# A change to a kernel

A Trainium2 kernel in raw Bass. Each change is traced through the code before it is run; then its result is given, and at the end why.

## The inputs

From the reference program:

~~~python
kernel_name = 'mk_sandwich_d2_jaxref_r8_917bb6'
~~~

The reference program's inputs, by name, type and shape:

~~~text
L0_attn_x: float32 [2, 1024, 256]
L0_attn_wq_codes: float32 [256, 2048]
L0_attn_wq_scales: float32 [8, 2048]
L0_attn_bq: float32 [2048]
L0_attn_wk_codes: float32 [256, 2048]
L0_attn_wk_scales: float32 [8, 2048]
L0_attn_bk: float32 [2048]
L0_attn_wv_codes: float32 [256, 2048]
L0_attn_wv_scales: float32 [8, 2048]
L0_attn_bv: float32 [2048]
L0_attn_wo_codes: float32 [2048, 256]
L0_attn_wo_scales: float32 [64, 256]
L0_attn_bo: float32 [256]
L0_ffn_gate_w: float32 [704, 256]
L0_ffn_up_w: float32 [704, 256]
L0_ffn_down_w: float32 [256, 704]
L0_ffn_gate_s: float32 [704]
L0_ffn_up_s: float32 [704]
L0_ffn_down_s: float32 [256]
L1_attn_w_attn: float32 [256, 768]
L1_attn_b_attn: float32 [768]
L1_attn_w_proj: float32 [256, 256]
L1_attn_b_proj: float32 [256]
L1_ffn_gate_w: float32 [16, 256]
L1_ffn_Wg: float32 [16, 256, 128]
L1_ffn_Wu: float32 [16, 256, 128]
L1_ffn_Wd: float32 [16, 128, 256]
L1_ffn_sWg: float32 [256, 256]
L1_ffn_sWu: float32 [256, 256]
L1_ffn_sWd: float32 [256, 256]
~~~

## The kernel

This version passes the check below. Parts that the changes do not touch are left out, as marked.

~~~python
import itertools
from contextlib import ExitStack
import concourse.bass as bass
from concourse import mybir
F32 = mybir.dt.float32
F32R = mybir.dt.float32r
F16 = mybir.dt.float16
BF16 = mybir.dt.bfloat16
ALU = mybir.AluOpType
ACT = mybir.ActivationFunctionType
AX = mybir.AxisListType
P = 128
BATCH, SEQ, C = 2, 1024, 256
TOK = BATCH * SEQ
TT = TOK // P
KC = C // P
NB = 512
GT = NB // P
EPS = 1e-5
H0, D0 = 16, 128
FP4_BLOCK = 32
# ... lines 22 to 30 left out
    def __init__(self, sem, base=0):
        self.sem, self.base, self.n = sem, base, 0
# ... lines 33 to 35 left out
    def wait(self, eng):
        eng.wait_ge(self.sem, self.base + self.n)
    def step(self, eng, ins):
        self.inc(ins)
        self.wait(eng)
class Core:
    pass
class Stage:
    def __init__(self, nc, ctx, name):
        self.nc, self.ctx, self.name = nc, ctx, name
    def sb(self, n, shape, dt=F32):
        return self.ctx.enter_context(self.nc.sbuf_tensor(f"{self.name}_{n}", shape, dt))
    def halves(self, n, shape):
        return [self.sb(f"{n}_{h}", shape, F32R) for h in ("hi", "lo")]
    def sem(self, n):
        return self.ctx.enter_context(self.nc.semaphore(f"{self.name}_{n}"))
def three_passes(nc, out, stationary, moving, start=True, stop=True):
    for n, (s, m) in enumerate(PASSES):
        ins = nc.tensor.matmul(out, stationary[s], moving[m], start=start and n == 0,
                               stop=stop and n == len(PASSES) - 1)
# ... lines 56 to 58 left out
        ins = three_passes(nc, out, stationary(kt), moving(kt), start=kt == 0, stop=kt == KC - 1)
# ... lines 60 to 87 left out
class Norm:
    groups = TT // GT
# ... lines 90 to 92 left out
        self.ahead, self.meanwhile = ahead, nothing
        self.done = dict(gpsimd=ahead, scalar=ahead, vector=ahead)
        self.scalings = 0
        self.lag = 0 if x is None else 2
        st = Stage(nc, ctx, name)
        small, at = {}, 0
# ... lines 99 to 105 left out
        self.loaded = [st.sem(f"loaded{g}") for g in range(self.groups if x is None else 2 * int(load))]
# ... lines 107 to 111 left out
            self.turned, self.hi_done, self.lo_done = (st.sem(n) for n in ("turned", "hi_done", "lo_done"))
# ... lines 113 to 117 left out
    def tiles(self, g):
        return range(g * GT, (g + 1) * GT)
    def part(self, a, g):
        return a[:, g * GT:(g + 1) * GT, :]
    def load_x(self, sp, g):
        rows = self.k.x_dram.rearrange("(g t p) c -> g p t c", t=GT, p=P)
        sp.dma_start(self.part(self.k.acc if self.x is None else self.x, g), rows[g]).then_inc(self.loaded[g if self.x is None else int(g == self.groups - 1)], 16)
# ... lines 125 to 139 left out
        cols = slice(g * GT, (g + 1) * GT)
# ... lines 141 to 149 left out
    def scale_x(self, pool, g):
        if self.out is None:
            self.scale_and_offset(pool, g, self.x_stats, self.x_ready)
# ... lines 153 to 164 left out
        tiles = list(self.tiles(g))
        for part in parts:
# ... lines 167 to 206 left out
    def stats_x(self, dve, g):
        if self.out is None:
            if self.x is not None:
                dve.wait_ge(self.x_final, g + 1)
            self.statistics(dve, self.k.acc if self.x is None else self.x, g, self.x_stats)
    def add_up(self, dve, g):
        self.add(dve, g)
        self.stats_x(dve, g)
# ... lines 215 to 231 left out
    def normalise_x(self, act, g):
        if self.out is None:
            act.wait_ge(self.x_ready, g + 1)
            self.normalise(self.k.acc if self.x is None else self.x, g, self.x_normed)
# ... lines 236 to 251 left out
    def take_lo(self, dve, g, banks, kts=range(KC)):
        dve.wait_ge(self.hi_done, g * KC + kts[-1] + 1)
        cols = slice(kts[0], kts[-1] + 1)
# ... lines 255 to 281 left out
    def vector(self, dve):
# ... lines 283 to 285 left out
        for g in range(self.done["vector"], self.groups):
            self.early_vector(dve, g)
        for g in self.last_groups():
            self.add_up(dve, g)
        if self.out is None:
# ... lines 291 to 297 stand in the diff
BATCH_GROUPS = TT // GT // BATCH
# ... lines 299 to 305 stand in the diff
    SQ = 32
    NSQ = P // SQ
    STORES, SLOTS = 4, 8
    WEIGH_AT, KEEP_AT, OUT_AT = 7, 11, (13, 15)
    TAIL = GROUPS * GT - GT + OUT_AT[1] + 1
    V_AT, V_FIRST = {13: (1, 0), 15: (1, 1), 1: (0, 2), 3: (0, 3)}, {0: 0, 1: 1, 2: 2, 3: 3}
    SPLIT_V, SPLIT_V_FIRST = {0: (0, 0), 4: (0, 1), 8: (1, 0), 9: (1, 1)}, {3: (0, 0), 5: (0, 1), 8: (1, 0), 9: (1, 1)}
    TURN_AT, TAKE_AT = {1: QG, 4: QG + 1}, {2: QG, 5: QG + 1}
# ... lines 314 to 320 stand in the diff
    def there(m, i, per_pass):
        return not isinstance(m, int) or 0 <= m * per_pass + i < passes * per_pass
    def wait(eng, sem, m, per_pass, count):
        value = m * per_pass + count
        if not isinstance(value, int) or value > 0:
            eng.wait_ge(sem, value)
# ... lines 327 to 339 left out
        for part in range(2):
# ... lines 341 to 345 left out
        for kind, unit, per_pass in (("qk", qk_unit(slot), QK), ("out", out_unit(slot), OUTS), ("v", v_unit(m, slot), V)):
# ... lines 347 to 366 left out
        at = ring_place(m, kind, unit) - 2
# ... lines 368 to 370 left out
        return earlier, number - (m if isinstance(m, int) else 1) * per_pass_of[earlier]
# ... lines 372 to 382 stand in the diff
        wo = st.halves("wo", [P, HP, C])
        q = st.halves("q", [P, HP, SEQ])
        key = st.halves("key", [P, HP, SEQ])
# ... lines 386 to 392 stand in the diff
        neg_max = st.sb("neg_max", [P, 2])
        total = st.sb("total", [P, half_tiles])
        over_total = st.sb("over_total", [P, half_tiles])
        spill = nc.dram_tensor(f"{name}_spill", (SLOTS, P, SEQ), F32, kind="Internal").ap()
        own_sems = []
        def sem(n):
# ... lines 399 to 405 stand in the diff
        qk_full, qk_hi_done, qk_done = (sem(n) for n in ("qk_full", "qk_hi_done", "qk_done"))
        v_full, v_taken, v_hi_done, v_done = (sem(n) for n in ("v_full", "v_taken", "v_hi_done", "v_done"))
        score_full, max_ready, exp_done, turned = (sem(n) for n in ("score_full", "max_ready", "exp_done", "turned"))
# ... lines 409 to 419 left out
        def qk_part(m, unit):
            half, head, u = unit // 8, unit // 4 % 2, unit % 4
            which = u // 2 if isinstance(m, int) and m == 0 and unit < 4 else 1 - u // 2
            return half % BATCH, head, which, u % 2
        def probT_part(part, kt):
            group, j = part // GT, part % GT
            hi, lo = probT_hi[:, j, :, :, kt % 2, :], probT_lo[:, group % 2, :, :, kt, :]
            return [a.rearrange("p a t n -> p t a n") for a in (hi, lo)]
        def part_pair(part):
            group, j = part // GT, part % GT
            lo = probT_lo[:, group % 2, :, :, 2 * j:2 * j + 2, :].rearrange("p a t k n -> p (a t) (k n)")
            return probT_hi[:, j, :, :, :, :].rearrange("p a t k n -> p (a t) (k n)"), lo
        by_dve = lambda m, part: isinstance(m, int) and m == passes - 1 and part in (PARTS - 3, PARTS - 1)
        def split_lo(engine, part, done):
            hi, lo = part_pair(part)
# ... lines 435 to 443 left out
        last = lambda m: isinstance(m, int) and m == passes - 1
        first = lambda m: isinstance(m, int) and m == 0
# ... lines 446 to 452 left out
        def v_piece(piece):
            head, p = piece // 2 % 2, piece % 2
# ... lines 455 to 502 stand in the diff
                    wait(sp, fetched[tile // GT % 2], m, 16 * TILES // 2, 16 * GT * (tile // GT // 2))
                sp.wait_ge(turned, group * GT + (tile % GT + 1))
                sp.dma_start(spill[tile % SLOTS], turned_prob[:, tile % 2, :]).then_inc(stored[tile % STORES], 16)
            def fetch(m, tile):
                group = m * GROUPS + tile // GT
                if tile % GT == 0:
                    wait(sp, weighed, group - 1, GT, 0)
# ... lines 510 to 560 stand in the diff
            norm.prepare(pool)
            nc.gpsimd.memset(scale_row[:], scale).then_inc(scale_set, 1)
# ... lines 563 to 604 stand in the diff
                        wait(pool, qk_done, m, QK, 8 + 4 * (head + 1))
                        hi, lo = (by_row(h[:, 0:2, :, head_cols(head)]) for h in w)
                        nc.gpsimd.tensor_tensor(lo, by_row(qk_codes[:, :, :, head_cols(head)]), f32(hi), ALU.subtract)
                        nc.gpsimd.tensor_scalar(bias_qk[:, head:head + 1], bias_in[:, head:head + 1], scale, 1.0, ALU.mult, ALU.mult)
                        nc.gpsimd.tensor_scalar(bias_qk[:, HP + head:HP + head + 1], bias_in[:, HP + head:HP + head + 1],
                                                1.0, 1.0, ALU.mult, ALU.mult).then_inc(wqk_ready, 1)
# ... lines 611 to 623 stand in the diff
                to, cols = v_piece(piece)
                nc.gpsimd.tensor_tensor(v[1][:, to, cols], v_whole[:, to, cols], f32(v[0][:, to, cols]),
                                        ALU.subtract).then_inc(v_done, 1)
# ... lines 627 to 649 left out
        def _(pe):
# ... lines 651 to 655 left out
            def project_qk(m, unit):
                b, head, which, c = qk_part(m, unit)
                cols = head_cols(head)
# ... lines 659 to 721 left out
            def slot(m, at):
                if there(m, at + 1, TILES):
                    score(m, at + 1)
                if first(m) and at in TURN_AT:
# ... lines 726 to 728 left out
                    norm.turn(pe, g, turn_banks(g)).then_inc(norm.turned, 1)
                for kind, unit in uses_of(m, at):
                    (project_qk if kind == "qk" else project_v if kind == "v" else output)(m, unit)
                if there(m, at - WEIGH_AT, PARTS):
                    weigh(m, at - WEIGH_AT)
# ... lines 734 to 743 stand in the diff
                project_qk(0, c)
            pe.wait_ge(first_w, 2)
            for c in range(QG):
# ... lines 747 to 749 left out
        def _(act):
            def take_qk(m, unit):
                b, head, which, c = qk_part(m, unit)
                wait(act, qk_full, m, QK, unit + 1)
                to = (q, key)[which][0][:, head, c * NB:(c + 1) * NB]
                nc.scalar.activation(to, ring_bank(m, "qk", unit), ACT.Identity,
                                     bias=bias_qk[:, which * HP + head:which * HP + head + 1]).then_inc(qk_hi_done, 1)
            def exp(m, tile):
                wait(act, max_ready, m, TILES, tile + 1)
                wait(act, turned, m, TILES, tile - 1)
                by_key = scores(tile).rearrange("p a (n b) -> p b (a n)", b=NSQ)
                nc.scalar.activation(prob[:, tile % 2, :].rearrange("p (b n) -> p b n", b=NSQ), by_key, ACT.Exp,
                                     bias=neg_max[:, tile % 2:tile % 2 + 1],
                                     accum_out=total[:, tile % half_tiles:tile % half_tiles + 1]).then_inc(exp_done, 1)
            def probT_take(m, part):
# ... lines 765 to 768 left out
                hi, lo = part_pair(part)
                nc.scalar.activation(hi, f32(lo), ACT.Copy).then_inc(hi_done, 1)
            def keep_o(m, group):
                wait(act, weighed, m, PARTS, (group + 1) * GT)
                wait(act, out_full, m, OUTS, 2 * group)
                nc.scalar.activation(o[0][:], o_bank(group), ACT.Copy).then_inc(o_hi_done, 1)
            def v_hi(m, piece):
# ... lines 776 to 778 left out
                to, cols = v_piece(piece)
                nc.scalar.activation(v[0][:, to, cols], v_whole[:, to, cols], ACT.Copy).then_inc(v_hi_done, 1)
            def weights(m, at):
                if not last(m):
                    if at in QK_HI:
                        head = QK_HI[at]
                        wait(act, multiplied, m, 4, 2 if head == 0 else 3)
                        wait(act, qk_full, m, QK, 8 + 4 * (head + 1))
                        nc.scalar.activation(by_row(w[0][:, 0:2, :, head_cols(head)]), by_row(qk_codes[:, :, :, head_cols(head)]),
                                             ACT.Copy).then_inc(w_hi_done, 1)
# ... lines 789 to 800 stand in the diff
                    probT_take(m, part)
                if (at - KEEP_AT) % GT == 0 and there(m, (at - KEEP_AT) // GT, GROUPS):
                    keep_o(m, (at - KEEP_AT) // GT)
                if first(m) and at in TAKE_AT:
                    g = TAKE_AT[at]
                    act.wait_ge(norm.turned, g + 1)
                    norm.take_hi(act, g, turn_banks(g))
                unit = qk_unit(at)
                if unit is not None and there(m, unit, QK):
# ... lines 810 to 815 stand in the diff
                if at < TILES:
                    weights(m, at)
                if last(m):
# ... lines 819 to 825 left out
                    if at in TAKE_X:
                        g = TAKE_X[at]
                        act.wait_ge(after.turned, g + 1)
                        after.take_hi(act, g, last_turn_banks(g))
            for g in range(QG):
# ... lines 831 to 853 stand in the diff
                hi, lo = (h[:, head, c * NB:(c + 1) * NB] for h in (q, key)[which])
                nc.vector.scalar_tensor_tensor(
                    out=lo, in0=ring_bank(m, "qk", unit),
                    scalar=bias_qk[:, which * HP + head:which * HP + head + 1],
                    in1=f32(hi), op0=ALU.add, op1=ALU.subtract).then_inc(qk_done, 1)
            def take_v(m, unit):
# ... lines 860 to 863 left out
                nc.vector.tensor_tensor(
                    v_whole[:, 2 * n:2 * n + 2, :], ring_bank(m, "v", unit).rearrange("p (t d) -> p t d", t=2),
                    bias_v[:].unsqueeze(1).broadcast_to([P, 2, HP * D0]), ALU.add).then_inc(v_taken, 1)
# ... lines 867 to 877 left out
            def invert(m, group):
                cols = slice(group % GT * GT, (group % GT + 1) * GT)
                nc.vector.reciprocal(over_total[:, cols], total[:, cols]).then_inc(inverted, 1)
            def add_up(m, unit):
                group, part = unit // 2, unit % 2
                b, c = group // GT % BATCH, group % QG
                if part == 0:
                    wait(dve, inverted, m, GROUPS, group + 1)
                wait(dve, out_full, m, OUTS, unit + 1)
                bank = ring_bank(m, "out", unit)
                for j in range(2):
                    t = part * 2 + j
                    to, at = k.acc[:, b * ST + c * GT + t, :], group % GT * GT + t
                    add = nc.vector.scalar_tensor_tensor(out=to, in0=bank[:, j * C:(j + 1) * C], scalar=over_total[:, at:at + 1],
                                                         in1=to, op0=ALU.mult, op1=ALU.add)
                add.then_inc(added, 1)
            def slot(m, at):
# ... lines 895 to 901 left out
                    o_lo(m, (at - KEEP_AT) // GT)
# ... lines 903 to 908 stand in the diff
                part = at + 1 - WEIGH_AT
                if there(m, part, PARTS) and by_dve(m, part):
                    dve.wait_ge(hi_done, (passes - 1) * PARTS + part + 1)
                    split_lo(nc.vector, part, lo_done_dve)
                if last(m):
                    if at in STATS_ACC:
                        g = STATS_ACC[at]
                        dve.wait_ge(added, (passes - 1) * OUTS + (6 if g == 0 else 8))
# ... lines 917 to 919 left out
                    if at == SCALE_MLP:
                        mlp.scale_first(dve, first_scaled)
                    if at in TAKE_X:
                        after.take_lo(dve, TAKE_X[at], last_turn_banks(TAKE_X[at]))
# ... lines 924 to 938 stand in the diff
def f32(ap):
    return ap.bitcast(F32)
class Mlp0:
    def __init__(self, nc, ctx, k, w_dram, scales_dram, out_scale):
        st = Stage(nc, ctx, "mlp0_in")
        self.nc, self.k, self.w_dram, self.scales_dram, self.out_scale = nc, k, w_dram, scales_dram, out_scale
        self.cols_up, self.cols_down = KC * IM, 2 * KC * IM
        self.cols = self.cols_down + C
        lent = k.x[:, TT - GT:, :].rearrange("p t n -> p (t n)")
        self.first_part, self.first_row = lent[:, 0:self.cols], lent[:, self.cols:self.cols + C]
        self.scales = st.sb("scales", [P, 2, N_FFN0])
        self.second_part = k.x[:, TT - 2 * GT:TT - GT, :].rearrange("p t n -> p (t n)")[:, 0:self.cols]
        self.first_halves = [k.xT[half][:, 0, SEQ:SEQ + self.cols] for half in range(2)]
        self.landed = [st.sem(f"landed{n}") for n in range(4)]
    def load_first(self, sp):
        sp.dma_start(self.first_part, self.w_dram[0]).then_inc(self.landed[0], 16)
        sp.dma_start(self.first_row, self.out_scale.partition_broadcast(P)).then_inc(self.landed[0], 16)
        sp.dma_start(self.scales[:], self.scales_dram.rearrange("s p n -> p s n")).then_inc(self.landed[0], 16)
    def load_second(self, sp):
        sp.dma_start(self.second_part, self.w_dram[1]).then_inc(self.landed[1], 16)
# ... lines 959 to 976 left out
        scales = self.scales
        cols_up, cols_down, cols = self.cols_up, self.cols_down, self.cols
# ... lines 979 to 996 left out
            staged, row = st.sb("staged", [P, N_FFN0 - 1, cols]), st.sb("row", [P, C])
# ... lines 998 to 1170 left out
                    nc.vector.scalar_tensor_tensor(out=hidden[:, s % 2, :], in0=slot(("step", s))[:, 1, :],
                                                   scalar=scales[:, 1, part_of(s):part_of(s) + 1], in1=gate_act[:, s % 2, :],
                                                   op0=ALU.mult, op1=ALU.mult).then_inc(prod_done, 1)
# ... lines 1174 to 1203 left out
        st = Stage(nc, ctx, "moe")
        self.nc, self.k, self.w_dram, self.router_dram, self.norm, self.final = nc, k, w_dram, router_dram, norm, final
# ... lines 1206 to 1210 left out
        self.steps = [(e, c, v) for v, (e, of) in enumerate(visits) for c in of]
# ... lines 1212 to 1217 left out
        self.cols = self.cols_down + C
# ... lines 1219 to 1224 left out
        self.landed = [st.sem(f"landed{x}") for x in range(self.STAGED)]
        self.w_hi_done, self.w_ready, self.router_landed, self.own, self.r_ready = (
            st.sem(x) for x in ("w_hi_done", "w_ready", "router_landed", "own", "r_ready"))
# ... lines 1228 to 1234 left out
        self.staged, self.w, self.gate_act, self.hidden, self.hid = staged, w, gate_act, hidden, hid
# ... lines 1236 to 1255 left out
        for bank, first, full in ((0, 0, self.gate_full), (1, self.cols_up, self.up_full)):
# ... lines 1257 to 1311 left out
        tiles = slice(b * TT // BATCH, (b + 1) * TT // BATCH)
# ... lines 1313 to 1335 left out
        hi, lo = (self.half_of(half, v, slice(0, self.cols)) for half in range(2))
# ... lines 1337 to 1363 left out
    def add_up(self, dve, p):
        e, c, v = self.steps[p]
        for j in range(GT):
            if j % 2 == 0:
                dve.wait_ge(self.down_full, 2 * p + j // 2 + 1)
            t = c * GT + j
            by, acc = self.weigh[:, e * TT + t:e * TT + t + 1], self.k.acc[:, t, :]
            if e == 0:
                ins = self.nc.vector.tensor_scalar(acc, self.down_tile(j), by, None, ALU.mult)
            else:
                ins = self.nc.vector.scalar_tensor_tensor(out=acc, in0=self.down_tile(j), scalar=by, in1=acc,
                                                          op0=ALU.mult, op1=ALU.add)
            if j % 2:
                ins.then_inc(self.acc_done, 1)
    def tiles(self, b):
        return slice(b * TT // BATCH, (b + 1) * TT // BATCH)
    def find_best(self, dve, b):
        dve.wait_ge(self.score_ready, b + 1)
        tiles = self.tiles(b)
# ... lines 1383 to 1386 left out
        tiles = self.tiles(b)
# ... lines 1388 to 1390 left out
        nc, link, tiles = self.nc, self.link, self.tiles(b)
# ... lines 1392 to 1423 left out
HG = 4
HEAD_ROWS = P // HG
ROWS = 64
# ... lines 1427 to 1429 left out
def attention1_stage(nc, k, name, ins, mlp, previous, before, after, moe):
    passes = H1 // HG
# ... lines 1432 to 1478 left out
    ROUTER_AT, LOGITS_AT, SIGMOID_AT, BEST_AT, WEIGH_AT = 84, range(TOTAL - 8, TOTAL - 4), TOTAL - 2, TOTAL - 1, TOTAL + 1
# ... lines 1480 to 1498 left out
    for step, job in in_order:
# ... lines 1500 to 1507 left out
        has.update((bank, job) for bank in banks)
# ... lines 1509 to 1544 left out
        st = Stage(nc, ctx, name)
# ... lines 1546 to 1549 left out
        bias_in, bias = st.sb("bias_in", [P, 1]), st.sb("bias", [P, 1])
        to_stack = st.sb("to_stack", [P, 2 * 2 * pairs, P], F32R)
        one, ones_key = st.sb("one", [P, 1]), st.sb("ones_key", [P, pairs])
# ... lines 1553 to 1556 left out
        qk = st.halves("qk", [P, chunks, NB])
# ... lines 1558 to 1560 left out
        consts, wv_landed, landed, w_free, w_ready, split = (
            st.sem(n) for n in ("consts", "wv_landed", "landed", "w_free", "w_ready", "split"))
        prepared, wv_ready, wp_ready, one_set = (
            st.sem(n) for n in ("prepared", "wv_ready", "wp_ready", "one_set"))
# ... lines 1565 to 1567 left out
        rows = lambda h: slice(h % 2 * ROWS, (h % 2 + 1) * ROWS)
        chunk = lambda c: slice(c * NB, (c + 1) * NB)
        batch_of = lambda half: half // passes
        flat = lambda a: a.rearrange("p a b -> p (a b)")
        main_places = lambda: [(first_use[g] + n, job) for g in sorted(first_use) for n, job in enumerate(jobs(g))]
        shift_uses = [early_use["shift", 0, 0]] + [use for use, job in main_places() if job[0] == "shift"]
        def load_weights(sp, half):
            m = half % passes
            sp.dma_start(w_in[:], ins["w_attn"][m:m + 1].squeeze(0)).then_inc(landed, 16)
            sp.dma_start(bias_in[:], ins["b_qk"][m:m + 1].squeeze(0)).then_inc(landed, 16)
# ... lines 1578 to 1801 left out
        moe.lend(staged=[rows_of(v_all)[:, n * moe.cols:(n + 1) * moe.cols] for n in range(moe.STAGED)],
                 w=[[of[0][n][:, 0:moe.cols] for n in range(2)] for of in (q, key)],
                 gate_act=[v[0][:].rearrange("p a b c -> p (a b c)")[:, chunk(n)] for n in range(2)],
                 hidden=[moe_hidden[:, n, :] for n in range(2)], hid=[[x[:, n, :] for n in range(2)] for x in qk],
                 slots=((0, 1), (2, MAX_BANKS + RING)),
                 down=[bank_of(last_turn + 2 + n) for n in range(2)], aux=[bank_of(last_turn + n) for n in range(2)])
# ... lines 1808 to 1825 left out
            def next_weights(half):
                if half < HALVES:
                    sp.wait_ge(w_free, half)
                    load_weights(sp, half)
# ... lines 1830 to 1878 left out
            def step(g):
                if 0 <= g + AHEAD < TOTAL:
                    hide_later(g + AHEAD)
                half, r = g // QUADS, g % QUADS
                if r == 9 and 0 <= half + 1 < HALVES:
                    take_v(half + 1)
                if r == 1 and 0 <= half + 2 < HALVES:
                    split_weights(pool, half + 2)
                if g < TOTAL and r in Y_AT and 0 <= half - Y_AT[r][0]:
                    make_y(half - Y_AT[r][0], Y_AT[r][1])
                for kind, of, c, n in jobs(g):
                    if kind == "sums":
                        pool.wait_ge(inverted, of * chunks + c + 1)
                        if of or c:
                            pool.wait_ge(y_split, splits(of, c - 1) if c else splits(of - 1, chunks - 1))
                        nc.gpsimd.tensor_tensor(wide[:], over_sum[:].unsqueeze(2).broadcast_to([P, GT * HG, HEAD_ROWS]),
                                                own_rows[:, of % 2, :].unsqueeze(1).broadcast_to([P, GT * HG, HEAD_ROWS]), ALU.mult).then_inc(widened, 1)
                for norm, pieces in ((before, X_PIECES), (after, NORM_PIECES)):
                    what, group, part = pieces.get(g, (None, 0, 0))
                    if (what, part) == ("acc", 2):
                        norm.scale_acc(pool, group)
                    if (what, part) == ("x", 2):
                        norm.scale_x(pool, group)
                if g in SPLIT_AT:
                    moe.split_lo(pool, SPLIT_AT.index(g))
                if g == TOTAL - 1:
                    moe.hidden_lo(pool, 0)
                if g >= TOTAL:
                    moe.gpsimd(pool, g - TOTAL)
                if g in LAST_Y:
                    make_y(HALVES - 1, chunks - 1, (LAST_Y.index(g),))
# ... lines 1910 to 2141 left out
            def step(g):
                if 0 <= g + LEAD < TOTAL:
                    half, n = (g + LEAD) // QUADS, (g + LEAD) % QUADS
                    fill = half * HALF_FILLS + fills_before[n]
                    for h in range(unit_fills(units[n])):
                        take_max(dve, half, n, fill, h, max_bank(fill + h))
                small(g)
                if g in X_PIECES:
                    before.piece(dve, *X_PIECES[g])
                if g in NORM_PIECES:
                    if g == min(NORM_PIECES):
                        wait_misc_read(dve, batch_done)
                    after.piece(dve, *NORM_PIECES[g])
                if g == ROUTER_AT:
                    moe.prepare(dve)
                if g == TOTAL - 2:
                    moe.product(dve, 0)
                if g == BEST_AT:
                    moe.find_best(dve, 0)
                    moe.take_best(dve, 0)
                if g == WEIGH_AT:
                    moe.weigh_best(dve, 0)
                if g >= TOTAL:
                    if g == TOTAL:
                        wait_misc_read(dve, last_outs["out", HALVES - 1, 0, 1])
                    if g == TOTAL + LAST_OUT:
                        wait_misc_read(dve, last_outs["out", HALVES - 1, chunks - 1, 1])
                    moe.vector(dve, g - TOTAL)
# ... lines 2170 to 2174 left out
def build(nc, ins, out):
    with ExitStack() as ctx:
        k = Core()
        def sb(n, s, d=F32):
            return ctx.enter_context(nc.sbuf_tensor(n, s, d))
        k.x_dram = ins["x"]
        k.acc = sb("acc_sb", [P, TT, C])
        k.xT = [sb(f"xT_{h}", [P, KC, TOK], F32R) for h in ("hi", "lo")]
# ... lines 2183 to 2186 left out
        room = sb("room_sb", [P, sum(Norm.sizes.values())])[:]
# ... lines 2188 to 2196 left out
def kernel(**inputs):
# ... lines 2198 to 2201 left out
    l0 = {n[len("L0_attn_"):]: a for n, a in given.items() if n.startswith("L0_attn_")}
    def chunks(gate, up, down):
        cut = [a.reshape(KC, P, -1, IM).transpose(2, 1, 0, 3).reshape(-1, P, KC * IM) for a in (gate, up)]
        return np.concatenate([*cut, down.reshape(-1, IM, C)], axis=2)
# ... lines 2206 to 2216 stand in the diff
    arrays["down_s"] = given["L0_ffn_down_s"]
    w_attn, b_attn = given["L1_attn_w_attn"], given["L1_attn_b_attn"]
    passes = H1 // HG
    qk = w_attn[:, :2 * C].reshape(KC, P, 2, passes, HG * D1)
# ... lines 2221 to 2244 left out
    for which, parts in enumerate(((0, 1, 0), (0, 0, 1))):
        for h, (n, part), d in itertools.product(range(HG), enumerate(parts), range(D1)):
# ... lines 2247 to 2252 left out
    arrays = {f"in_{n}": np.ascontiguousarray(a) for n, a in arrays.items()}
# ... lines 2254 to 2259 left out
~~~

## The check

Each version is built for the chip and then run in the instruction-level simulator with its race detector on. The run must end, and the outputs must be finite and agree with the reference within bounds. A version can fail by a data race, a semaphore race, a deadlock, NaN or inf, wrong values, a read of memory that it has not written, or a refusal by the build. The simulator fills memory that was never written with NaN and refuses most reads of bytes that still belong to an earlier tile.

## Change 1, to the kernel above

~~~diff
--- before.py
+++ after.py
@@ -291,7 +291,6 @@
             for g in range(self.ahead, self.groups):
                 self.take_lo(dve, g, self.banks(g))
 HP = 2
-WQKV = 3 * KC * HP * D0
 WO = HP * C
 ST = SEQ // P
 QG = ST // GT
@@ -299,7 +298,8 @@
 def attention0_stage(nc, k, name, ins, after, mlp):
     scale = float(D0) ** -0.5
     passes = H0 // HP
-    scale_rows = FP4_BLOCK
+    nq = KC * HP * D0
+    assert nq == WO
     half_tiles = HP * ST
     TILES, GROUPS, PARTS = BATCH * half_tiles, BATCH * half_tiles // GT, BATCH * half_tiles
     QK, V, V_PIECES, OUTS = 16, 8, 8, 2 * GROUPS
@@ -314,7 +314,9 @@
     SCALE_Q, MULTIPLY = 10, {12: 0, 13: 1, 18: 2, 28: 3}
     QK_HI, QK_LO, V_HI, V_LO = {18: 0, 24: 1}, {19: 0, 26: 1}, 21, 22
     WO_HI, WO_LO = {5: 0, 13: 1}, {6: 0, 14: 1}
-    LOAD_AFTER = {0: "q", 1: "k", 2: "v", 5: "o"}
+    LOAD_AFTER = {1: "qk codes", 3: "qk scales", 5: "bias", 9: "v", 21: "wo"}
+    LOAD_NEXT_STAGE = {1: "x 0", 3: "x 1", 6: "second", 17: "first"}
+    SET_ACC = {13: 0, 14: 1, 17: 2, 18: 3}
     STATS_ACC, NORM_ACC, ADD_X, NORM_X = {25: 0, 28: 1}, {27: 0, 30: 1}, {31: 0, 33: 1}, {32: 0, 34: 1}
     TURN_X, TAKE_X = {35: 0, 37: 1}, {36: 0, 38: 1}
     SCALE_MLP, FIRST_HI = 34, 35
@@ -372,11 +374,13 @@
     with ExitStack() as ctx:
         st = Stage(nc, ctx, name)
         staged = k.x[:].rearrange("p t c -> p (t c)")
-        codes, scales = staged[:, 0:WQKV + WO], staged[:, WQKV + WO:]
+        qk_codes_in, qk_scales_in, v_in, wo_in = (staged[:, n * 2 * nq:(n + 1) * 2 * nq] for n in range(4))
+        codes = [qk_codes_in[:, 0:nq], qk_codes_in[:, nq:], v_in[:, 0:nq], wo_in[:, 0:nq]]
+        scales = [qk_scales_in[:, 0:nq], qk_scales_in[:, nq:], v_in[:, nq:], wo_in[:, nq:]]
         scale_row, one = st.sb("scale_row", [P, 1]), st.sb("one", [P, 1])
-        bias_in = st.sb("bias_in", [P, 2 * HP])
+        bias_all = st.sb("bias_all", [P, 2 * HP + HP * D0])
+        bias_in, bias_v_in = bias_all[:, 0:2 * HP], bias_all[:, 2 * HP:]
         bias_qk = st.sb("bias_qk", [P, 2 * HP])
-        bias_v_in = st.sb("bias_v_in", [P, HP * D0])
         bias_v = st.sb("bias_v", [P, HP * D0])
         consts = st.sem("consts")
         w = st.halves("w", [P, 3, KC, HP * D0])
@@ -386,7 +390,7 @@
         v = st.halves("v", [P, ST, HP * D0])
         v_whole = st.sb("v_whole", [P, ST, HP * D0])
         prob, turned_prob = st.sb("prob", [P, 2, SEQ]), st.sb("turned_prob", [P, 2, SEQ])
-        norm = Norm(nc, ctx, k, "norm0", room=turned_prob[:, 0, :])
+        norm = Norm(nc, ctx, k, "norm0", room=v_whole[:, ST - 2:, :].rearrange("p t d -> p (t d)"))
         probT_hi = st.sb("probT_hi", [P, GT, NSQ, GT, 2, SQ], F32R)
         probT_lo = st.sb("probT_lo", [P, 2, NSQ, GT, ST, SQ], F32R)
         o = st.halves("o", [P, NB])
@@ -399,7 +403,8 @@
             own_sems.append(nc.alloc_semaphore(f"{name}_{n}"))
             return own_sems[-1]
         landed, acc_set = sem("landed"), sem("acc_set")
-        landed_q, landed_k, landed_v, landed_o = (sem(f"landed_{x}") for x in "qkvo")
+        landed_first = sem("landed_first")
+        landed_qk, landed_v, landed_o = (sem(f"landed_{x}") for x in ("qk", "v", "o"))
         first_w, wqk_ready, wv_ready, wo_ready = (sem(n) for n in ("first_w", "wqk_ready", "wv_ready", "wo_ready"))
         multiplied, w_hi_done, wo_hi_done, scale_set, split = (
             sem(n) for n in ("multiplied", "w_hi_done", "wo_hi_done", "scale_set", "split"))
@@ -455,48 +460,44 @@
             return slice(p * GT, (p + 1) * GT), head_cols(head)
         @block.sync
         def _(sp):
-            def load_part(m, which, done):
-                part = bass.ds(m * HP * D0, HP * D0)
-                x = "qkv"[which]
-                to = slice(which * KC * HP * D0, (which + 1) * KC * HP * D0)
-                sp.dma_start(codes[:, to].rearrange("p (k n) -> p k n", k=KC),
-                             ins[f"w{x}_codes"].rearrange("(k p) n -> p k n", p=P)[:, :, part]).then_inc(done, 16)
-                rows = ins[f"w{x}_scales"].rearrange("(k b) n -> b k n", k=KC)
-                for b in range(P // scale_rows):
-                    sp.dma_start(scales[b * scale_rows:(b + 1) * scale_rows, to].rearrange("p (k n) -> p k n", k=KC),
-                                 rows[b:b + 1, :, part].squeeze(0).partition_broadcast(scale_rows)).then_inc(done, 16)
-            def load_wo(m, done):
-                sp.dma_start(codes[:, WQKV:].rearrange("p (h n) -> p h n", h=HP),
-                             ins["wo_codes"].rearrange("(h p) n -> p h n", p=P)[:, bass.ds(m * HP, HP), :]).then_inc(done, 16)
-                rows = ins["wo_scales"].rearrange("(h b) n -> b h n", b=P // scale_rows)
-                for b in range(P // scale_rows):
-                    sp.dma_start(scales[b * scale_rows:(b + 1) * scale_rows, WQKV:].rearrange("p (h n) -> p h n", h=HP),
-                                 rows[b:b + 1, bass.ds(m * HP, HP), :].squeeze(0).partition_broadcast(scale_rows)).then_inc(done, 16)
+            def weights_of(m, cols):
+                return ins["w_qkvo"][bass.ds(m, 1)].squeeze(0)[:, cols]
+            def load_weights(m, first_col, some, done):
+                cols = slice(first_col, first_col + some)
+                sp.dma_start(staged[:, cols], weights_of(m, cols)).then_inc(done, 16)
             def load_bias(m, done):
-                for which, x in enumerate("qk"):
-                    sp.dma_start(bias_in[:, which * HP:(which + 1) * HP],
-                                 ins[f"b{x}"][:, bass.ds(m * HP, HP)]).then_inc(done, 16)
-                sp.dma_start(bias_v_in[:], ins["bv"][bass.ds(m * HP * D0, HP * D0)].partition_broadcast(P)).then_inc(done, 16)
-            def set_acc(g):
-                sp.wait_ge(norm.turned, g + 1)
-                for t in norm.tiles(g):
-                    sp.dma_start(k.acc[:, t, :], ins["bo"].partition_broadcast(P)).then_inc(acc_set, 16)
+                sp.dma_start(bias_all[:], ins["b_qkv"][bass.ds(m, 1)].squeeze(0)).then_inc(done, 16)
+            def set_acc(t):
+                sp.dma_start(k.acc[:, t, :], ins["bo"].partition_broadcast(P)).then_inc(acc_set, 16)
             def next_weights(m, what):
-                if what == "q":
+                if what == "qk codes":
                     if first(m):
                         sp.wait_ge(first_w, 2)
-                        sp.wait_ge(wv_ready, 1)
                     else:
                         wait(sp, wqk_ready, m, 2, 0)
-                    load_part(m + 1, 0, landed_q)
-                    load_bias(m + 1, landed_q)
-                elif what == "k":
-                    load_part(m + 1, 1, landed_k)
+                    load_weights(m + 1, 0, 2 * nq, landed_qk)
+                elif what == "qk scales":
+                    load_weights(m + 1, 2 * nq, 2 * nq, landed_qk)
+                elif what == "bias":
+                    wait(sp, wv_ready, m, 1, 1)
+                    load_bias(m + 1, landed_qk)
                 elif what == "v":
-                    load_part(m + 1, 2, landed_v)
+                    load_weights(m + 1, 4 * nq, 2 * nq, landed_v)
                 else:
                     wait(sp, wo_ready, m, 2, 2)
-                    load_wo(m + 1, landed_o)
+                    load_weights(m + 1, 6 * nq, 2 * nq, landed_o)
+            def next_stage(what):
+                if what == "x 0":
+                    sp.wait_ge(wqk_ready, 2 * (passes - 1))
+                    after.load_x(sp, 0)
+                elif what == "x 1":
+                    after.load_x(sp, 1)
+                elif what == "second":
+                    sp.wait_ge(wv_ready, passes)
+                    mlp.load_second(sp)
+                else:
+                    sp.wait_ge(wo_ready, 2 * passes)
+                    mlp.load_first(sp)
             def store(m, tile):
                 group = m * GROUPS + tile // GT
                 if tile % GT == 0:
@@ -510,51 +511,52 @@
                 sp.wait_ge(stored[tile % STORES], (group + 1) * 16)
                 sp.dma_start(probT_lo[:, tile // GT % 2, :, tile % GT, :, :].bitcast(F32).rearrange("p a k n -> p a (k n)"),
                              spill[tile % SLOTS].rearrange("(a i) (b n) -> (i b) a n", a=NSQ, b=NSQ)).then_inc(fetched[tile // GT % 2], 16)
+            def between(m, tile):
+                if first(m) and tile in SET_ACC:
+                    n = SET_ACC[tile]
+                    sp.wait_ge(norm.turned, QG + n // 2 + 1)
+                    for t in range(ST + 2 * n, ST + 2 * n + 2):
+                        set_acc(t)
+                if not last(m) and tile in LOAD_AFTER:
+                    next_weights(m, LOAD_AFTER[tile])
+                if last(m) and tile in LOAD_NEXT_STAGE:
+                    next_stage(LOAD_NEXT_STAGE[tile])
             def exchange(m):
                 for group in range(GROUPS):
                     tiles = range(group * GT, (group + 1) * GT)
                     for t in tiles[:3]:
                         store(m, t)
+                        between(m, t)
                     for t in tiles[:2]:
                         fetch(m, t)
                     store(m, tiles[3])
+                    between(m, tiles[3])
                     for t in tiles[2:]:
                         fetch(m, t)
-                    if first(m) and group == 1:
-                        for g in range(QG, norm.groups):
-                            set_acc(g)
-                    if not last(m) and group in LOAD_AFTER:
-                        next_weights(m, LOAD_AFTER[group])
-                    if last(m) and group == 4:
-                        sp.wait_ge(wo_ready, 2 * passes)
-                        for g in range(after.ahead):
-                            after.load_x(sp, g)
-                        mlp.load_first(sp)
-                        mlp.load_second(sp)
             for g in range(QG):
                 norm.load_x(sp, g)
             sp.dma_start(k.ident[:], ins["ident"]).then_inc(consts, 16)
-            load_part(0, 0, consts)
-            load_bias(0, norm.loaded[QG])
-            load_part(0, 1, norm.loaded[QG])
+            load_weights(0, 0, nq, consts)
+            load_weights(0, 2 * nq, nq, consts)
+            load_weights(0, nq, nq, landed_first)
+            load_weights(0, 3 * nq, nq, landed_first)
+            load_bias(0, landed_first)
             for g in range(QG, norm.groups):
                 norm.load_x(sp, g)
-            load_part(0, 2, landed)
-            load_wo(0, landed)
+            load_weights(0, 4 * nq, 2 * nq, landed)
+            load_weights(0, 6 * nq, 2 * nq, landed)
             for g in range(QG):
-                set_acc(g)
+                sp.wait_ge(norm.turned, g + 1)
+                for t in norm.tiles(g):
+                    set_acc(t)
             exchange(0)
             with sp.Fori(1, passes - 1) as m:
                 exchange(m)
             exchange(passes - 1)
-        loads_of_part = 16 * (1 + P // scale_rows)
-        loads_of_bias = 16 * (2 + 1)
-        first_q, first_k, first_others = 16 + loads_of_part, loads_of_bias + loads_of_part + 16, 2 * loads_of_part
-        nq = KC * HP * D0
         flat = lambda t: t[:].rearrange("p a b c -> p (a b c)")
-        qk_codes = codes[:, 0:2 * nq].rearrange("p (x k n) -> p x k n", x=2, k=KC)
+        qk_codes = qk_codes_in.rearrange("p (x k n) -> p x k n", x=2, k=KC)
         head_cols = lambda head: slice(head * D0, (head + 1) * D0)
-        wo_cols = lambda head: slice(WQKV + head * C, WQKV + (head + 1) * C)
+        wo_codes = lambda head: codes[3][:, head * C:(head + 1) * C]
         by_row = lambda a: a.rearrange("p x k n -> p (x k) n")
         @block.gpsimd
         def _(pool):
@@ -563,42 +565,41 @@
             nc.gpsimd.memset(one[:], 1.0).then_inc(scale_set, 1)
             def first_weights():
                 pool.wait_ge(scale_set, 2)
-                pool.wait_ge(norm.loaded[QG], first_k)
+                pool.wait_ge(landed_first, 3 * 16)
                 nc.gpsimd.tensor_scalar(bias_qk[:, 0:HP], bias_in[:, 0:HP], scale, 1.0, ALU.mult, ALU.mult).then_inc(scale_set, 1)
                 nc.gpsimd.tensor_scalar(bias_qk[:, HP:], bias_in[:, HP:], 1.0, 1.0, ALU.mult, ALU.mult).then_inc(scale_set, 1)
                 nc.gpsimd.tensor_scalar(bias_v[:], bias_v_in[:], 1.0, 1.0, ALU.mult, ALU.mult).then_inc(scale_set, 1)
-                for g in range(QG, norm.groups):
+                norm.scale_x(pool, QG)
+                pool.wait_ge(landed, 2 * 16)
+                values = slice(2 * nq, 3 * nq)
+                nc.gpsimd.tensor_tensor(codes[2], codes[2], scales[2], ALU.mult).then_inc(split, 1)
+                pool.wait_ge(split, 1)
+                nc.gpsimd.tensor_tensor(flat(w[0])[:, values], codes[2], one[:].broadcast_to([P, nq]), ALU.mult).then_inc(split, 1)
+                pool.wait_ge(split, 2)
+                nc.gpsimd.tensor_tensor(flat(w[1])[:, values], codes[2], f32(flat(w[0])[:, values]), ALU.subtract).then_inc(wv_ready, 1)
+                for g in range(QG + 1, norm.groups):
                     norm.scale_x(pool, g)
-                values = slice(2 * nq, WQKV)
-                pool.wait_ge(landed, first_others)
-                nc.gpsimd.tensor_tensor(codes[:, values], codes[:, values], scales[:, values], ALU.mult).then_inc(split, 1)
-                pool.wait_ge(split, 1)
-                nc.gpsimd.tensor_tensor(flat(w[0])[:, values], codes[:, values], one[:].broadcast_to([P, nq]), ALU.mult).then_inc(split, 1)
-                pool.wait_ge(split, 2)
-                nc.gpsimd.tensor_tensor(flat(w[1])[:, values], codes[:, values], f32(flat(w[0])[:, values]),
-                                        ALU.subtract).then_inc(wv_ready, 1)
-                nc.gpsimd.tensor_tensor(codes[:, WQKV:], codes[:, WQKV:], scales[:, WQKV:], ALU.mult).then_inc(split, 1)
+                nc.gpsimd.tensor_tensor(codes[3], codes[3], scales[3], ALU.mult).then_inc(split, 1)
                 pool.wait_ge(split, 3)
                 wo_hi = wo[0][:].rearrange("p a b -> p (a b)")
-                nc.gpsimd.tensor_tensor(wo_hi, codes[:, WQKV:], one[:].broadcast_to([P, WO]), ALU.mult).then_inc(split, 1)
+                nc.gpsimd.tensor_tensor(wo_hi, codes[3], one[:].broadcast_to([P, WO]), ALU.mult).then_inc(split, 1)
                 pool.wait_ge(split, 4)
                 for head in range(HP):
-                    nc.gpsimd.tensor_tensor(wo[1][:, head, :], codes[:, wo_cols(head)], f32(wo[0][:, head, :]),
+                    nc.gpsimd.tensor_tensor(wo[1][:, head, :], wo_codes(head), f32(wo[0][:, head, :]),
                                             ALU.subtract).then_inc(wo_ready, 1)
             def weights(m, at):
                 if not last(m):
                     if at == SCALE_Q:
-                        wait(pool, landed_q, m, loads_of_part + loads_of_bias, loads_of_part + loads_of_bias)
-                        nc.gpsimd.tensor_tensor(scales[:, 0:nq], scales[:, 0:nq], scale_row[:].broadcast_to([P, nq]),
+                        wait(pool, landed_qk, m, 3 * 16, 3 * 16)
+                        nc.gpsimd.tensor_tensor(scales[0], scales[0], scale_row[:].broadcast_to([P, nq]),
                                                 ALU.mult).then_inc(split, 1)
                     if at in MULTIPLY:
                         which = MULTIPLY[at]
                         if which == 0:
                             wait(pool, split, m, 1, 5)
-                        else:
-                            wait(pool, (landed_k, landed_v, landed_o)[which - 1], m, loads_of_part, loads_of_part)
-                        cols = slice(which * nq, (which + 1) * nq)
-                        nc.gpsimd.tensor_tensor(codes[:, cols], codes[:, cols], scales[:, cols], ALU.mult).then_inc(multiplied, 1)
+                        elif which > 1:
+                            wait(pool, (landed_v, landed_o)[which - 2], m, 16, 16)
+                        nc.gpsimd.tensor_tensor(codes[which], codes[which], scales[which], ALU.mult).then_inc(multiplied, 1)
                     if at in QK_LO:
                         head = QK_LO[at]
                         wait(pool, w_hi_done, m, 3, 1 if head == 0 else 3)
@@ -611,13 +612,13 @@
                     if at == V_LO:
                         wait(pool, w_hi_done, m, 3, 2)
                         wait(pool, v_taken, m, V, V)
-                        values = slice(2 * nq, WQKV)
-                        nc.gpsimd.tensor_tensor(flat(w[1])[:, values], codes[:, values], f32(flat(w[0])[:, values]), ALU.subtract)
+                        values = slice(2 * nq, 3 * nq)
+                        nc.gpsimd.tensor_tensor(flat(w[1])[:, values], codes[2], f32(flat(w[0])[:, values]), ALU.subtract)
                         nc.gpsimd.tensor_scalar(bias_v[:], bias_v_in[:], 1.0, 1.0, ALU.mult, ALU.mult).then_inc(wv_ready, 1)
                 if not first(m) and at in WO_LO:
                     head = WO_LO[at]
                     wait(pool, wo_hi_done, m, 2, head - 1)
-                    nc.gpsimd.tensor_tensor(wo[1][:, head, :], codes[:, wo_cols(head)], f32(wo[0][:, head, :]),
+                    nc.gpsimd.tensor_tensor(wo[1][:, head, :], wo_codes(head), f32(wo[0][:, head, :]),
                                             ALU.subtract).then_inc(wo_ready, 1)
             def v_lo(m, piece):
                 wait(pool, v_hi_done, m, V_PIECES, piece + 1)
@@ -734,10 +735,9 @@
                 if last(m) and at in TURN_X:
                     g = TURN_X[at]
                     after.turn(pe, g, last_turn_banks(g)).then_inc(after.turned, 1)
-            pe.wait_ge(consts, first_q)
+            pe.wait_ge(consts, 3 * 16)
             for g in range(QG):
                 norm.turn(pe, g, norm.banks(g)).then_inc(norm.turned, 1)
-            pe.wait_ge(scale_set, 5)
             pe.wait_ge(first_w, 1)
             for c in range(QG):
                 pe.wait_ge(norm.lo_done, (c + 1) * KC)
@@ -789,12 +789,12 @@
                     if at == V_HI:
                         wait(act, multiplied, m, 4, 3)
                         wait(act, v_full, m, V, V)
-                        nc.scalar.activation(flat(w[0])[:, 2 * nq:WQKV], codes[:, 2 * nq:WQKV], ACT.Copy).then_inc(w_hi_done, 1)
+                        nc.scalar.activation(flat(w[0])[:, 2 * nq:3 * nq], codes[2], ACT.Copy).then_inc(w_hi_done, 1)
                 if not first(m) and at in WO_HI:
                     head = WO_HI[at]
                     wait(act, multiplied, m, 4, 0)
                     wait(act, out_full, m, OUTS, 0 if head else -4)
-                    nc.scalar.activation(wo[0][:, head, :], codes[:, wo_cols(head)], ACT.Copy).then_inc(wo_hi_done, 1)
+                    nc.scalar.activation(wo[0][:, head, :], wo_codes(head), ACT.Copy).then_inc(wo_hi_done, 1)
             def slot(m, at):
                 part = at + 1 - WEIGH_AT
                 if there(m, part, PARTS):
@@ -810,6 +810,8 @@
                     take_qk(m, unit)
                 if there(m, at + 1, TILES):
                     exp(m, at + 1)
+                if first(m) and at == 0:
+                    norm.normalise_x(act, QG + 1)
                 piece = v_split_at(m, at)
                 if piece is not None and there(m, piece, V_PIECES):
                     v_hi(m, piece)
@@ -831,23 +833,22 @@
                 norm.normalise_x(act, g)
             for g in range(QG):
                 norm.take_turned(act, g)
+            act.wait_ge(scale_set, 5)
             for unit in range(4):
                 take_qk(0, unit)
-                if unit == 1:
-                    for g in range(QG, norm.groups):
-                        norm.normalise_x(act, g)
+            norm.normalise_x(act, QG)
             each_slot(act, slot)
         @block.vector
         def _(dve):
             steps = norm.link
             def first_weights(which):
                 at = slice(which * nq, (which + 1) * nq)
-                hi, lo = (h[:].rearrange("p a b c -> p (a b c)")[:, at] for h in w)
-                dve.wait_ge(norm.loaded[QG] if which else consts, first_k if which else first_q)
-                steps.step(dve, nc.vector.scalar_tensor_tensor(out=codes[:, at], in0=codes[:, at], scalar=1.0 if which else scale,
-                                                               in1=scales[:, at], op0=ALU.mult, op1=ALU.mult))
-                steps.step(dve, nc.vector.tensor_copy(hi, codes[:, at]))
-                nc.vector.tensor_tensor(lo, codes[:, at], f32(hi), ALU.subtract).then_inc(first_w, 1)
+                hi, lo = (flat(h)[:, at] for h in w)
+                dve.wait_ge(landed_first if which else consts, 3 * 16)
+                steps.step(dve, nc.vector.scalar_tensor_tensor(out=codes[which], in0=codes[which], scalar=1.0 if which else scale,
+                                                               in1=scales[which], op0=ALU.mult, op1=ALU.mult))
+                steps.step(dve, nc.vector.tensor_copy(hi, codes[which]))
+                nc.vector.tensor_tensor(lo, codes[which], f32(hi), ALU.subtract).then_inc(first_w, 1)
             def take_qk_lo(m, unit):
                 b, head, which, c = qk_part(m, unit)
                 wait(dve, qk_hi_done, m, QK, unit + 1)
@@ -903,6 +904,8 @@
                 if first(m) and at in TAKE_AT:
                     norm.take_lo(dve, TAKE_AT[at], turn_banks(TAKE_AT[at]))
                 if first(m) and at == OUT_AT[0]:
+                    dve.wait_ge(acc_set, 16 * ST)
+                if first(m) and at == OUT_AT[0] + half_tiles:
                     dve.wait_ge(acc_set, 16 * TT)
                 for kind, unit in uses_of(m, at):
                     (take_qk_lo if kind == "qk" else take_v if kind == "v" else add_up)(m, unit)
@@ -924,15 +927,13 @@
             for g in range(QG):
                 norm.add_up(dve, g)
             first_weights(0)
+            first_weights(1)
             for g in range(QG):
                 norm.take_lo(dve, g, norm.banks(g))
-            dve.wait_ge(norm.loaded[QG], first_k)
-            norm.stats_x(dve, QG)
-            first_weights(1)
+            norm.add_up(dve, QG)
             for unit in range(4):
                 take_qk_lo(0, unit)
-                if unit == 0:
-                    norm.add_up(dve, QG + 1)
+            norm.add_up(dve, QG + 1)
             each_slot(dve, slot)
     nc.clear_and_free_semaphores(own_sems)
     nc.all_engine_barrier()
@@ -2206,11 +2207,17 @@
     def pad_hidden(a):
         return np.pad(a, [(0, N_FFN0 * IM - INTER0)] + [(0, 0)] * (a.ndim - 1))
     arrays = {"x": l0["x"].reshape(TOK, C)}
-    for n in "qkvo":
-        arrays[f"w{n}_codes"], arrays[f"w{n}_scales"] = l0[f"w{n}_codes"], l0[f"w{n}_scales"]
-    for n in "qk":
-        arrays[f"b{n}"] = l0[f"b{n}"].reshape(H0, D0).T
-    arrays["bv"], arrays["bo"] = l0["bv"], l0["bo"]
+    by_pass = H0 // HP
+    def in_part(a):
+        return a.reshape(KC, P, by_pass, HP * D0).transpose(2, 1, 0, 3).reshape(by_pass, P, -1)
+    def out_part(a):
+        return a.reshape(by_pass, HP, P, C).transpose(0, 2, 1, 3).reshape(by_pass, P, -1)
+    w0 = {n: [(out_part if n == "o" else in_part)(a) for a in (l0[f"w{n}_codes"], np.repeat(l0[f"w{n}_scales"], FP4_BLOCK, axis=0))]
+          for n in "qkvo"}
+    arrays["w_qkvo"] = np.concatenate([w0["q"][0], w0["k"][0], w0["q"][1], w0["k"][1], *w0["v"], *w0["o"]], axis=2)
+    by_head = [l0[f"b{n}"].reshape(by_pass, HP, D0).transpose(0, 2, 1) for n in "qk"]
+    arrays["b_qkv"] = np.concatenate([*by_head, np.repeat(l0["bv"].reshape(by_pass, 1, HP * D0), P, axis=1)], axis=2)
+    arrays["bo"] = l0["bo"]
     arrays["ffn0_w"] = chunks(*(pad_hidden(given[f"L0_ffn_{n}_w"]).T for n in ("gate", "up")),
                               pad_hidden(given["L0_ffn_down_w"].T))
     arrays["ffn0_scales"] = np.stack([pad_hidden(given[f"L0_ffn_{n}_s"]).reshape(N_FFN0, IM).T for n in ("gate", "up")])
~~~

### Trace

1. The diff by hunk.
 - WQKV goes. nq = KC·HP·D0 = 512, with assert nq == WO (HP·C = 512).
 - LOAD_AFTER is keyed by tile; LOAD_NEXT_STAGE and SET_ACC are new.
 - `staged` (k.x, 4096 columns) becomes four 1024-column parts; bias_in and bias_v_in become views of bias_all.
 - norm0's room moves from turned_prob to the last two tiles of v_whole.
 - Semaphores landed_first and landed_qk replace landed_q and landed_k.
 - SP: whole-row loads, `between`, `next_stage`, set_acc per tile.
 - Pool, ACT and DVE prologues are reordered; acc_set is awaited twice.
 - The host packs w_qkvo and b_qkv.

2. Does the packing match the columns? DRAM order is q codes, k codes, q scales, k scales, v codes, v scales, o codes, o scales. SBUF has codes[0]=0:512, codes[1]=512:1024, scales[0]=1024:1536, scales[1]=1536:2048, v at 2048:3072, wo at 3072:4096. in_part gives (pass, p, k, n), the old "(k p) n -> p k n" per pass. The repeat by 32 puts scale row 4k+b on partitions 32b..32b+31, as the old broadcasts did. out_part gives (pass, p, h, C), the old "(h p) n". Biases: 2+2+256 columns, d on partitions for the q and k ones. All match.

3. Prologue counts. consts receives ident, q codes and q scales = 48; PE and DVE wait for 3*16. landed_first receives k codes, k scales and bias = 48; Pool and DVE wait for 48. landed receives the v and o pairs = 32; Pool waits for 2*16. norm.loaded[QG] now carries x alone, so `add_up(QG)` can replace the special wait plus stats_x; the body of `add` is left out.

4. PE loses `pe.wait_ge(scale_set, 5)`. Who then orders bias_qk? ACT gains `act.wait_ge(scale_set, 5)` before take_qk. DVE's take_qk_lo reads bias_qk after qk_hi_done, which comes from ACT after that wait. bias_v was written by the same fifth increment, so it too is behind qk_hi_done. Closed.

5. Does the new prologue order cycle? DVE: add_up 0,1; first_weights 0,1; take_lo 0,1; add_up(2); take_qk_lo 0..3; add_up(3). Pool: biases, scale_x(2), v weights, scale_x(3), wo. ACT: take_qk 0..3, normalise_x(2), slots, normalise_x(3) in slot 0 after exp(1).
 scale_x(2) needs DVE's add_up(2), which needs hi_done from ACT's earlier take_turned and loads that SP issues without a wait. take_qk needs scale_set 5, which precedes scale_x(2) on Pool. add_up(3) needs qk_hi_done 4, and ACT gives that before normalise_x(2). PE's turn of group 2 is at slot 1 and of group 3 at slot 4, both after ACT's normalisations. v weights need only landed. No cycle.
 Pool's split runs 1, 2, 3, 4, and SCALE_Q of pass 0 makes it 5, as `wait(pool, split, m, 1, 5)` expects.

6. Norm room in v_whole[:, 6:8, :], 512 columns. Norm.sizes is left out, so the fit cannot be summed. Lifetime: the last reader is ACT's normalise_x(3) in slot 0. The first overwriter is take_v of unit 3, tiles 6 and 7, at slot 3. That unit is batch 0 and needs only groups 0 and 1, so x_normed does not order it. In slot 3 PE first does score(4). Two score buffers of two banks would make it wait for exp(2), which ACT issues in slot 1 behind the normalisation; ScalarE's queue is strict FIFO. The body of score is left out. Pool's scale_x(3) and DVE's statistics come before x_ready, so they are behind the same edge. The old place, turned_prob, would indeed clash with a late normalisation; v_whole avoids that.

7. Reloads for pass m+1.
 - Tile 1, qk codes: wait first_w 2 or wqk_ready 2m; all readers of pass m−1 (slots 18, 19, 24, 26) are done, scales included, since w_hi waits on multiplied.
 - Tile 5, bias: wv_ready m+1. bias_in's last reader, slot 26 of pass m−1, is behind the tile 1 wait; bias_v_in's is the wv_ready producer. In pass 0 the initial bias readers precede wv_ready 1, as they did under the old wait.
 - Tile 9, v: covered by the same wv_ready.
 - Tile 21, wo: wo_ready 2m+2; pass m gives its two at slots 6 and 14.
 Could the removed `wv_ready 1` before the q load matter? The first load now touches only 0:1024, read only by first_weights, so no.

8. Landing counts. landed_qk gets 48 per pass (codes, scales, bias), awaited as 48m+48 at slot 10; MULTIPLY 1 at 13 needs no other wait. The next pass's first increment follows wqk_ready, hence follows that wait. landed_v and landed_o get 16 per pass with 16m+16; their next loads follow wv_ready and wo_ready. No wait can be met by a later load.

9. Next stage in pass 7. x 0 and x 1 fill columns 0:2048 after wqk_ready 14 = 2·7. Second fills 2048:2816 after wv_ready 8 = 1+7. First fills 3072:4096 after wo_ready 16 = 2+14, whose last increment is at slot 14, before tile 17. Both x loads still raise after.loaded[0]. No stall.

10. set_acc. Prologue: tiles 0..7, 8 DMAs, 128. SET_ACC n=0,1 writes tiles 8..11 after norm.turned 3; n=2,3 writes 12..15 after turned 4. Total 256. DVE waits for 128 at slot 13 and 256 at slot 29. Out groups 0..3 touch tiles 0..7 and group 4 starts at 29, so the data split is right.

11. Can the wait for 128 be met by the ninth DMA? Completion is not FIFO per issuing engine, and the Trainium skill, in its DMA page, warns of two DMAs in flight on one semaphore. The ninth is issued after store(13), which needs turned 14. If DVE turns tile 13 in slot 13 ahead of the wait, the two are unordered. If that turn falls in slot 14, the wait comes first. The turn's place is in the left-out DVE lines before the wait. ACT's exp(at+1) waiting for turned of tile at−1 allows either. The printed lines do not establish the race. The choice of 13, equal to OUT_AT[0], fits a wait placed first but does not prove it.

12. Dynamic slices: `ins["w_qkvo"][bass.ds(m, 1)].squeeze(0)[:, cols]` has static size 1, and its SBUF side keeps partitions in dim 0. The old code also squeezed a view with a dynamic slice. Offsets are whole fp32 elements.

13. Weighing. Packing, counts, reloads and prologue order all close. The riskiest new access is DVE's wait for acc_set at 128 in slot 13, with norm0's room in v_whole next. SP's `sp.wait_ge(turned, ...)` inside store(13) is the line that would hold the ninth DMA back, provided tile 13 is turned after that wait. The forecast is a pass, with a semaphore race on acc_set as the main alternative.

Verdict before the run: it passes the check (chance of passing: 60 in 100).

### Result

The version passed the check. It also gave the right result on a Trainium2 chip.

## Why change 1 passed

A near version failed with a data race:

~~~text
RaceCondition: Single-core race (core 0)
WRITE(attn0_turned_prob) without proper synchronization with prior op READ(attn0_turned_prob) which is Pool instruction #21, but this WRITE is only synchronized with Pool instructions through #17.
Prior Instruction I-728 :  PL TensorTensor wait:S[norm0_x_stats]>=4 out=[dt.float32@attn0_turned_prob_set+176:[[2048, 128], [1, 4]]] in=[dt.float32@attn0_turned_prob_set+144:[[2048, 128], [1, 4]], dt.float32@attn0_turned_prob_set+128:[[2048, 128], [1, 4]]] op=AluOpType.pow  update:S[norm0_pool_own]++1
[cut]
~~~

From that version to this one:

~~~diff
--- before.py
+++ after.py
@@ -292,5 +292,4 @@
                 self.take_lo(dve, g, self.banks(g))
 HP = 2
-WQKV = 3 * KC * HP * D0
 WO = HP * C
 ST = SEQ // P
@@ -392,5 +391,5 @@
         v_whole = st.sb("v_whole", [P, ST, HP * D0])
         prob, turned_prob = st.sb("prob", [P, 2, SEQ]), st.sb("turned_prob", [P, 2, SEQ])
-        norm = Norm(nc, ctx, k, "norm0", room=turned_prob[:, 0, :])
+        norm = Norm(nc, ctx, k, "norm0", room=v_whole[:, ST - 2:, :].rearrange("p t d -> p (t d)"))
         probT_hi = st.sb("probT_hi", [P, GT, NSQ, GT, 2, SQ], F32R)
         probT_lo = st.sb("probT_lo", [P, 2, NSQ, GT, ST, SQ], F32R)
~~~

The place most easily broken is norm0's scratch. Change 1 puts `norm.scale_x(pool, g)` for the last group behind the v weights on Pool, DVE's `norm.add_up(dve, QG + 1)` behind the four `take_qk_lo`, and ACT's `norm.normalise_x(act, QG + 1)` in slot 0 after `exp(1)`. By then the softmax can already be turning tiles into `turned_prob[:, tile % 2, :]`, since no printed wait holds it back for Pool's last `scale_x`.

The near version kept `room=turned_prob[:, 0, :]`. Its message names Pool #21, a `pow` that waits for `norm0_x_stats>=4`, so it is the fourth group's `scale_x`. It reads columns 128 to 131 and 144 to 147. A write to `attn0_turned_prob` is ordered only through Pool #17. That write is likely DVE's turn of tile 0; the message does not name it.

The line that prevents this is `room=v_whole[:, ST - 2:, :].rearrange("p t d -> p (t d)")`. Those tiles are first overwritten by a later `take_v`, likely unit 3 in slot 3. That is probably ordered through the score banks and ACT's `exp(2)`, issued after the normalisation, but the body of `score` is not printed. The deciding rule, that reuse of bytes needs an ordering edge from the last reader, comes from the message. The run with the race detector on confirms that the new place is ordered.

The trace in hindsight. The forecast was right. Step 6 decided it: it saw that `turned_prob` "would indeed clash with a late normalisation" and followed the new room to its first overwriter. It rested on the left-out bodies of `score`, the first lines of `take_v`, and `Norm.sizes`.

One false step. Step 7: "pass m gives its two at slots 6 and 14" fails for m = 0, because `WO_LO` is guarded by `not first(m)`; there `first_weights` gives both. The count 2m + 2 stands.

Step 11 left open whether the ninth `acc_set` DMA could meet the wait for 128. The turn's place is left out; the clean run settles that doubt for the checker. The run also settles the room's fit, the prologue's freedom from deadlock and the dynamic slices.

To carry over. When a prologue's work is moved later into the main loop, check every scratch buffer it borrows: find the borrowed buffer's first regular write and name the wait that puts it after the last moved reader, on each engine that reads it.
